# A change to a kernel

A Trainium2 kernel in raw Bass. Each change is traced through the code before it is run; then its result is given, and at the end why.

## The inputs

From the reference program:

~~~python
kernel_name = 'mk_hybrid_d1_jaxref_r8_7aa3c0'
~~~

The reference program's inputs, by name, type and shape:

~~~text
L0_attn_a_x: float32 [16, 256, 128]
L0_attn_a_Wqkv: float32 [128, 384]
L0_attn_a_bqkv: float32 [384]
L0_attn_a_Wproj: float32 [128, 128]
L0_attn_a_bproj: float32 [128]
L0_attn_b_ln_w: float32 [128]
L0_attn_b_ln_b: float32 [128]
L0_attn_b_W_in: float32 [128, 580]
L0_attn_b_dt_bias: float32 [4]
L0_attn_b_A_log: float32 [4]
L0_attn_b_D: float32 [4]
L0_attn_b_rms_w: float32 [256]
L0_attn_b_W_out: float32 [256, 128]
L0_ffn_norm1_w: float32 [128]
L0_ffn_norm2_w: float32 [128]
L0_ffn_Wq: float32 [128, 128]
L0_ffn_Wdkv: float32 [64, 128]
L0_ffn_Wuk: float32 [128, 64]
L0_ffn_Wuv: float32 [128, 64]
L0_ffn_Wo: float32 [128, 128]
L0_ffn_ln_g: float32 [64]
L0_ffn_ln_b: float32 [64]
L0_ffn_gate_w: float32 [4, 128]
L0_ffn_gate_b: float32 [4]
L0_ffn_W1: float32 [4, 512, 128]
L0_ffn_b1: float32 [4, 512]
L0_ffn_W2: float32 [4, 128, 512]
L0_ffn_b2: float32 [4, 128]
~~~

## The kernel

This version passes the check below. Parts that the changes do not touch are left out, as marked.

~~~python
from contextlib import ExitStack
import numpy as np
import concourse.bass as bass
from concourse import mybir
F32 = mybir.dt.float32
BF16 = mybir.dt.bfloat16
ALU = mybir.AluOpType
ACT = mybir.ActivationFunctionType
AX = mybir.AxisListType
P = 128
NB, T, C = 16, 256, 128
NT = T // P
H, HD = 16, 8
G, CL = 4, 4
LAT = 64
NE, DH = 4, 512
HC = DH // P
DI, DS, MH, MP = 256, 32, 4, 64
KQ = 9 * HD
KM = KQ + 3
UNITS = 12
YR = 2 * HD
V_PAIR, V_SECOND, V_WIDTH = 64, 32, 32
PR_RING = 6
SCALE = float(HD) ** -0.5
MASKED = -1e30
TOKENS = NB * T
TR = 256
REGION = TR + TOKENS
NTILE = TOKENS // TR + NE - 1
RW = 2 * C + 1
NO_TOKEN = 2 * TOKENS - 1
U32 = mybir.dt.uint32
# ... lines 34 to 37 left out
        self.layer, self.ring, self.m = layer, ring, n % ring
        self.x, self.n, self.use = loop(c, ring), loop(n, ring), loop(n // ring, 1)
        self.use_before = loop((n - 1) // ring, 1)
def batch(layer, it, c, ring, count=NB):
    return Batch(layer, it, c, ring, count)
def done(b, d, per):
    return (b.n - d + 1) * per
def wait(eng, sem, value):
    if value is None or (isinstance(value, int) and value <= 0):
        return
    eng.wait_ge(sem, value)
def bf16_bits(v):
    return (np.ascontiguousarray(v, dtype=np.float32).view(np.uint32) >> 16).astype(np.uint16)
def constants():
# ... lines 52 to 74 left out
    part = np.zeros((3, 2))
# ... lines 76 to 134 left out
def program(nc, x_in, w, out, layers="AFSF"):
    with ExitStack() as ctx:
        def sb(name, shape, dt=F32):
            return ctx.enter_context(nc.sbuf_tensor(name, shape, dt))
        def sem(name):
            return ctx.enter_context(nc.semaphore(name))
        bank = [ctx.enter_context(nc.psum_tensor(f"bank{i}", [P, 512], F32)) for i in range(8)]
        X = sb("X", [P, NB * T])
        X1 = sb("X1", [P, NB * T])
        W = {}
# ... lines 145 to 151 left out
        ident = W["c_ident"]
# ... lines 153 to 163 left out
        rs = sb("rs", [P, 8, 4])
        XN = sb("XN", [P, 4 * P])
        HT = sb("HT", [P, 2, 512])
# ... lines 167 to 184 left out
        PR = sb("PR", [P, PR_RING, 512])
        YO = sb("YO", [P, NT * H * HD])
        rec = sb("rec", [P, NT * H])
        YT = sb("YT", [P, T])
        bias_r = X1[0:3, 0:NBIAS]
        bias_hi = X1[0:3, NBIAS:NBIAS * 3 // 2].bitcast(BF16)
        bias_mid = X1[0:3, NBIAS * 3 // 2:NBIAS * 2].bitcast(BF16)
        LG = sb("LG", [P, 16])
        gmax = sb("gmax", [P, 2, 4])
        geq = sb("geq", [P, 2, 16])
        OH = sb("OH", [P, 2, 16])
        k32 = [k[:, :].bitcast(F32) for k in k_tiles]
        HID = [q[:, :].bitcast(F32)[:, 0:HC * TR].rearrange("p (c t) -> p c t", c=HC) for q in q_tiles[0:2]]
        WC = [k32[1][:, 0:2 * DH], k32[1][:, 2 * DH:], k32[2][:, 0:2 * DH]]
# ... lines 199 to 213 stand in the diff
        from_e = sb("from_e", [P, NE + 1, NTILE])
        of_e = sb("of_e", [P, NE, NTILE])
        at_e = sb("at_e", [P, NE, NTILE])
        tile_f = sb("tile_f", [P, 2, NTILE])
        tile_u = sb("tile_u", [P, 2, NTILE], U32)
        YE = sb("YE", [P, 2, 512])
        rows_dram = nc.dram_tensor("rows_dram", (NE * REGION, RW), F32).ap()
        x_mid = nc.dram_tensor("x_mid", (TOKENS, C), F32).ap()
        YS = YE[:, 0, :]
        q_dram = nc.dram_tensor("q_dram", (3, 3, HD, H, T), BF16).ap()
        k_dram = nc.dram_tensor("k_dram", (3, HD, 3, H, T), BF16).ap()
        a_dram = nc.dram_tensor("a_dram", (3, H, 3 * HD * G, 64), F32).ap()
        names = """settled ones_rows early_loaded rest_loaded x_loaded x_rest_loaded const_set v_ones bias_split a_exp
            scores_ready score_maxed max_split max_T max_rows
            st_ready exps_done pv_done y_copied y_turned y_reciprocal y_normed y_T y_T_copied y_projected resid_added
            x_bn x_moments rstd_steps x_normed xT_ready hT_ready
            lat_ready q_ready lat_bn lat_moments lat_rstd lat_normed latT_psum latT_ready k_ready v_ready
            rope_product roped_sum v_copied part_hi part_rest part_mid part_lo
            a_proj a_v_ordered a_evac_act a_evac_dve
            e_bn e_moments e_rstd e_normed e_xT e_hT e_logits e_route
            r_src r_first r_sums r_rank r_place r_counts r_table r_pads
            t_w t_T t_hT t_hid t_act t_dve t_y t_out x_back x_back_rest out_done""".split()
        S = {n: sem(n) for n in names}
# ... lines 237 to 244 stand in the diff
        N_LOADS = len(w)
        EARLY = ("a_w", "a_b", "c_ident", "bias_rows", "c_part", "rows", "c_identb", "c_masks", "a_wo")
        FIRST_LOAD = 2
        S_BANK, ST_BANK, YACC_BANK, Y_BANK = (3, 4), (0, 1), 5, 2
        def xcols(b):
            return bass.ds(b.x * T, T)
        def xtile(b, t):
            return bass.ds(b.x * T + t * P, P)
        def tile_order(ap):
            return ap.rearrange("p (g x c) -> p x g c", g=G, x=NT)
        def settle(eng):
            eng.sem_inc(S["settled"], 1)
# ... lines 257 to 260 left out
        def dve_stats(dve, kind, b):
            if kind == "A" and isinstance(b.x, int) and b.x == FIRST_LOAD:
                dve.wait_ge(S["x_rest_loaded"], 16)
            if b.layer == 1 and isinstance(b.x, int) and b.x < 3:
                dve.wait_ge(S["resid_added"], b.x + 1)
            wait(dve, S["rstd_steps"], cnt(kind, b, 2, 7, 0))
            wait(dve, S["x_normed"], cnt(kind, b, 2, 4, 0))
            for t in range(NT):
                dve.bn_stats(st[:, t, :], X[:, xtile(b, t)]).then_inc(S["x_bn"], 1)
# ... lines 270 to 275 left out
        def dve_bias_split(dve):
# ... lines 277 to 290 left out
            dve.tensor_copy(b2_rows[:, :].rearrange("p (e t c) -> p e t c", e=NE, t=4),
                            bias_parts[:, 0:NE * C].rearrange("p (e c) -> p e c", e=NE).unsqueeze(2)
                            .broadcast_to([3, NE, 4, C])).then_inc(s, 1)
# ... lines 294 to 296 left out
            dve.tensor_scalar(d_quarter[:, :], W["rows"][:, 28:32], 0.25, None, ALU.mult).then_inc(s, 1)
            dve.wait_ge(s, 9)
        def dve_norm(dve, kind, b):
# ... lines 300 to 302 left out
            for t in range(NT):
                dve.tensor_scalar(XN[:, t * P:(t + 1) * P], X[:, xtile(b, t)], mv[:, t, 0:1],
                                  rs[:, r, t:t + 1], ALU.subtract, ALU.mult).then_inc(S["x_normed"], 1)
            if kind == "M":
                for t in range(NT):
                    dve.tensor_scalar(X1[:, xtile(b, t)], X[:, xtile(b, t)], mv[:, t, 0:1],
                                      rs[:, 1, t:t + 1], ALU.subtract, ALU.mult).then_inc(S["x_normed"], 1)
        def dve_a_evac(dve, b):
            dve.wait_ge(S["a_proj"], b.x * 2 + 2)
            wait(dve, a_written[(b.m + 2) % 3], before_done(b, 16))
            for c in (2, 3):
                dve.tensor_scalar(QKVG[:, :].rearrange("p (t c) -> p c t", c=CL)[:, c, :],
                                  bank[6][0:96, (c - 2) * T:(c - 1) * T], W["a_b"][:, c:c + 1], None,
                                  ALU.add).then_inc(S["a_evac_dve"], 1)
        def dve_rope(dve, b, which):
            dve.wait_ge(S["q_ready" if which == 0 else "k_ready"], b.n - NB + 1)
            wait(dve, S["roped_sum"], (b.n - NB) * 2 + which)
            dve.tensor_tensor(roped[:, which, :], bank[7][:, :], W["c_rope"][:, :],
                              ALU.mult).then_inc(S["rope_product"], 1)
            dve.wait_ge(S["rope_product"], (b.n - NB) * 2 + which + 1)
            wait(dve, S["part_rest"], b.n * 2)
            wait(dve, S["part_hi"], b.n * 2)
            dve.tensor_tensor(RT[:, which, :], roped[:, which, 0:T], roped[:, which, T:2 * T],
                              ALU.add).then_inc(S["roped_sum"], 1)
# ... lines 327 to 357 left out
        def dve_max(dve, b, u):
            dve.wait_ge(S["scores_ready"], b.n * UNITS + u + 1)
# ... lines 360 to 362 left out
            src = bank[S_BANK[u % 2]]
            if j < 2:
                h = head(q, 2 * j)
                dve.tensor_reduce(NM[:, b.m, h:h + 3:2, 1], src[:, :].rearrange("p (h k) -> p h k", h=2),
                                  AX.X, ALU.max, negate=True).then_inc(S["score_maxed"], 1)
            else:
                dve.tensor_reduce(NM[:, b.m, head(q, 0):head(q, 0) + 7:2, 0], src[:, :].rearrange("p (h k) -> p h k", h=4),
                                  AX.X, ALU.max, negate=True).then_inc(S["score_maxed"], 1)
        def dve_y(dve, b):
            dve.wait_ge(S["y_turned"], b.n + 1)
            src = bank[Y_BANK][:, :].rearrange("p (m c) -> p m c", c=YR)
            dve.reciprocal(rec[:, :], src[:, :, HD]).then_inc(S["y_reciprocal"], 1)
# ... lines 375 to 379 left out
        def dve_resid(dve, kind, b):
            dve.wait_ge(S["y_projected"], b.n + 1)
            dst = X if kind == "A" else X1
            dve.tensor_tensor(dst[:, xcols(b)], dst[:, xcols(b)], bank[Y_BANK][:, T:2 * T],
                              ALU.add).then_inc(S["resid_added"], 1)
        def pool_rstd(pool, kind, b):
            pool.wait_ge(S["x_moments"], b.n * 2 + 2)
            s0 = cnt(kind, b, 2, 7, 0)
            wait(pool, S["x_normed"], cnt(kind, b, 2, 4, 0))
# ... lines 389 to 396 left out
        def rstd_chain(pool, s, s0, var, rs, n, double):
            r = lambda k: rs[:, k, 0:n]
            settle(pool)
            pool.tensor_scalar(r(0), var, 1e-5, None, ALU.add).then_inc(s, 1)
# ... lines 401 to 413 left out
            pool.tensor_scalar(r(4), r(3), 1e-6, None, ALU.add).then_inc(s, 1)
# ... lines 415 to 420 left out
        def pool_lat_rstd(pool, b):
# ... lines 422 to 425 left out
            pool.tensor_scalar(lrs[:, 0, :], lmv[:, :, 1], 1e-5, None, ALU.add).then_inc(S["lat_rstd"], 1)
# ... lines 427 to 435 left out
        def pool_a_v(pool, b):
            pool.wait_ge(a_loaded[b.m], b.use * 48 + 48)
# ... lines 438 to 441 left out
        def pool_max_split(pool, b):
            nm = NM[:, b.m, :, :].rearrange("p h x -> p (h x)")
            pool.wait_ge(S["score_maxed"], (b.n + 1) * UNITS)
# ... lines 445 to 482 left out
        def act_v(act, kind, b):
# ... lines 484 to 487 left out
            src = bank[6 if kind == "M" else 7][:, 0:T].rearrange("p (m d) -> p m d", d=HD)
            src = src.rearrange("p (m s) d -> p m s d", s=2)
            dst = v_places(b.m)[:, :, :, 0:HD]
# ... lines 491 to 517 left out
        def act_y_T(act, kind, b):
            act.wait_ge(S["y_T"], b.n + 1)
            wait(act, S["y_projected"], b.n)
            for t in range(NT):
                src, dst = bank[Y_BANK][:, t * P:(t + 1) * P], YT[:, t * P:(t + 1) * P]
                if kind == "A":
                    src = src.rearrange("p (g r c) -> p g r c", g=G, c=CL)
                    dst = dst.rearrange("p (r g c) -> p g r c", g=G, c=CL)
# ... lines 526 to 537 left out
        def pe_a_proj(pe, b):
            pe.wait_ge(S["hT_ready"], b.n + 1)
            wait(pe, S["v_copied"], b.n)
# ... lines 541 to 552 left out
        def pe_qlat(pe, b):
# ... lines 554 to 559 left out
            wait(pe, S["rope_product"], n * 2)
# ... lines 561 to 571 left out
        def pe_kv(pe, b):
            n = b.n - NB
            pe.wait_ge(S["latT_ready"], n + 1)
            pe.wait_ge(S["rope_product"], n * 2 + 1)
# ... lines 576 to 608 left out
        def pe_s(pe, kind, b, u):
            if u % (UNITS // 2) == 0:
                pe.wait_ge(qk_packed[b.m][u // (UNITS // 2)], b.use * 64 + 64)
            wait(pe, S["score_maxed"], b.n * UNITS + u - 1)
# ... lines 613 to 618 left out
        def pe_max_T(pe, kind, b):
            pe.wait_ge(S["max_split"], b.n * 4 + 4)
            wait(pe, S["max_rows"], b.n)
            if kind == "A":
                pe.wait_ge(S["a_evac_act"], min2(b.x + 3, NB) * 2)
                if isinstance(b.x, int) and b.x + 2 >= NB:
                    pe.wait_ge(S["rope_product"], (b.x + 2 - NB) * 2 + 1)
            else:
                pe.wait_ge(S["rope_product"], rope_count(b, 2))
            pe.transpose(bank[7][0:6 * H, 0:P // 2].bitcast(BF16),
                         NMP[:, :, :].rearrange("p a n -> p (a n)"), identb[:, :]).then_inc(S["max_T"], 1)
        def pe_st(pe, kind, b, u):
            if u == 0:
                pe.wait_ge(maxrow_landed[b.m], b.use * 16 + 16)
            wait(pe, S["exps_done"], b.n * UNITS + u - 1)
            score_unit(pe, b, u, 1, masks(kind, 1), KM, bank[ST_BANK[u % 2]], S["st_ready"])
        def pe_pv(pe, b, u):
# ... lines 636 to 638 left out
            if q == 0:
                pe.wait_ge(S["v_copied"], b.n + 1)
                wait(pe, S["y_copied"], b.n)
            pe.wait_ge(S["exps_done"], b.n * UNITS + u + 1)
            end = (q // 2 + 1) * T
            for key_tile, cols in ((0, T), (1, P)):
                for i in range(4):
                    h = head(q, i)
                    v, at = (u - 2 + i // 2, i % 2 * T) if key_tile == 0 else (u, i * P)
                    place = (key_tile * H + h) // 2 * V_PAIR + h % 2 * (V_SECOND - YR)
                    rows = slice(i * V_WIDTH, (i + 1) * V_WIDTH)
# ... lines 650 to 653 left out
        def pe_y_turn(pe, b):
            pe.wait_ge(S["y_copied"], b.n + 1)
            wait(pe, S["resid_added"], b.n)
# ... lines 657 to 666 left out
        def pe_project(pe, kind, b):
# ... lines 668 to 670 left out
            for t in range(NT):
                dst = bank[Y_BANK][:, T + t * P:T + (t + 1) * P]
# ... lines 673 to 690 left out
        def sp_a_in(sp, b):
            sp.wait_ge(a_written[b.m], b.use * 16 + 16)
            wait(sp, S["part_rest"], b.n * 2)
            wait(sp, S["k_ready_a"], b.x)
            src = a_dram[b.m].rearrange("h (o d g) t -> o h d (g t)", o=3, g=G)
            for op in range(3):
                sp.dma_start(RT[:, op, :], src[op]).then_inc(a_loaded[b.m], 16)
        def sp_parts(sp, b, op):
            for i, made in enumerate(("part_hi", "part_mid", "part_lo")):
                sp.wait_ge(S[made], b.n * 2 + op + 1)
                dst = q_dram[b.m, i] if op == 0 else k_dram[b.m, :, i]
                sp.dma_start(dst.rearrange("d h t -> h d t"), parts[:, op, i, :]).then_inc(parts_written[b.m][op], 16)
        def sp_pack(sp, b, op, half):
            sp.wait_ge(parts_written[b.m][op], b.use * 48 + 48)
# ... lines 705 to 707 left out
            if not isinstance(b.n, int) or b.n >= 3:
                sp.wait_ge(S["st_ready"], (b.n - 3) * UNITS + (half + 1) * UNITS // 2)
                settle(sp)
            cols = slice(half * H * T // 2, (half + 1) * H * T // 2)
            if op == 0:
                src = q_dram[b.m].rearrange("i d h t -> (i d) (h t)")[:, cols]
                sp.dma_start(q_tiles[b.m][0:KQ, cols], src.unsqueeze(1).broadcast_to(
                    [3 * HD, 3, H * T // 2])).then_inc(qk_packed[b.m][half], 16)
            else:
                src = k_dram[b.m].rearrange("d i h t -> (d i) (h t)")[:, cols]
                for i in range(3):
                    sp.dma_start(k_tiles[b.m][i * 3 * HD:(i + 1) * 3 * HD, cols],
                                 src).then_inc(qk_packed[b.m][half], 16)
        PHASES = ("st", "y_copy", "max_T", "prelude", "s", "max", "y_turn", "pv", "y", "y_T", "project")
        PRELUDE = {"M": {"stats": 0, "norm": 3.5, "T": 4.5, "proj": 5.5, "latnorm": 6, "hi0": 7.5, "split0": 7.5,
# ... lines 723 to 728 left out
        def batch_steps(kind):
            steps = [(tau, "prelude", step, 0) for step, tau in PRELUDE[kind].items()]
# ... lines 731 to 734 left out
            steps += [(last_s, "max", "max", 0), (last_s + 2.0, "max_T", "max_T", 0)]
            steps += [(last_pv + 0.5, "y_copy", "y_copy", 0), (last_pv + 2.0, "y_turn", "y_turn", 0),
                      (last_pv + 2.0, "y", "y", 0), (last_pv + 3.0, "y_T", "y_T", 0),
                      (last_pv + 4.0, "project", "project", 0)]
            return steps
        STEPS = {kind: batch_steps(kind) for kind in "AM"}
        def attention_slot(at):
            order = []
            for d in range(4, -1, -1):
                b = at(d)
                if b is None:
                    continue
                for tau, phase, step, u in STEPS["A" if b.layer == 0 else "M"]:
# ... lines 748 to 763 stand in the diff
                if layer == 1 and c == start + 1:
                    eng.wait_ge(S["resid_added"], NB)
                if layer == 0 and c == FIRST_LOAD:
                    eng.wait_ge(S["rest_loaded"], 16 * (N_LOADS - len(EARLY)))
                slot(None, c)
            with eng.Fori(0, (NB - 1 - loop) // 3) as it:
# ... lines 770 to 776 stand in the diff
                if first(kind, b, FIRST_LOAD):
                    dve_bias_split(dve)
            elif step == "norm":
                dve_norm(dve, kind, b)
            elif step == "proj" and kind == "A":
# ... lines 782 to 785 left out
            elif step == "latnorm" and kind == "M":
# ... lines 787 to 831 left out
        def pe_part(pe, kind, step, b, u):
# ... lines 833 to 852 left out
            elif step == "project":
# ... lines 854 to 858 left out
                sp_parts(sp, b, int(step[-1]))
            elif step[:4] == "pack":
                sp_pack(sp, b, int(step[4]), int(step[5]))
        S["k_ready_a"] = sem("a_v_ready")
        NU = NB // 2
# ... lines 864 to 873 stand in the diff
            dve.wait_ge(S["e_bn"], b.n * 4 + 4)
            settle(dve)
            for t in range(4):
                dve.bn_aggr(mv[:, t, :], st[:, t, :]).then_inc(S["e_moments"], 1)
# ... lines 878 to 883 stand in the diff
            pool.wait_ge(s, v + 1)
            settle(pool)
            pool.tensor_tensor(rs[:, 1, :], rs[:, 0, :], mv[:, :, 1], ALU.add).then_inc(s, 1)
            pool.wait_ge(s, v + 2)
            settle(pool)
            pool.tensor_scalar(rs[:, 2, :], rs[:, 1, :], 1e-6, None, ALU.add).then_inc(s, 1)
            pool.wait_ge(s, v + 3)
            settle(pool)
# ... lines 892 to 910 stand in the diff
            wait(act, S["e_logits"], done(b, 2, 1))
            act.activation(HT[:, b.m, :], bank[6][:, :], ACT.Identity,
# ... lines 913 to 919 stand in the diff
            mm.then_inc(S["e_logits"], 1)
        grp = lambda ap: ap.rearrange("p (t e) -> p t e", e=NE)
        def dve_e_route(dve, b):
            s, v = S["e_route"], b.n * 6
            wide = lambda ap: ap.unsqueeze(2).broadcast_to([P, 4, NE])
            dve.wait_ge(S["e_logits"], b.n + 1)
            wait(dve, S["r_rank"], b.n)
            dve.tensor_tensor(LG[:, :], bank[7][:, 0:16], W["rows"][:, 0:16], ALU.add).then_inc(s, 1)
            dve.wait_ge(s, v + 1)
            dve.tensor_reduce(gmax[:, 0, :], grp(LG[:, :]), AX.X, ALU.max).then_inc(s, 1)
            dve.wait_ge(s, v + 2)
            dve.tensor_tensor(grp(geq[:, 0, :]), grp(LG[:, :]), wide(gmax[:, 0, :]), ALU.is_equal).then_inc(s, 1)
            dve.wait_ge(s, v + 3)
            dve.tensor_tensor(geq[:, 1, :], geq[:, 0, :], W["c_rank"][:, :], ALU.mult).then_inc(s, 1)
            dve.wait_ge(s, v + 4)
            dve.tensor_reduce(gmax[:, 1, :], grp(geq[:, 1, :]), AX.X, ALU.max).then_inc(s, 1)
            dve.wait_ge(s, v + 5)
            dve.tensor_tensor(grp(OH[:, b.m, :]), grp(geq[:, 1, :]), wide(gmax[:, 1, :]), ALU.is_equal).then_inc(s, 1)
        def dve_e_sums(dve, b):
            s, v = S["r_sums"], b.n * 2
            dve.wait_ge(S["e_route"], b.n * 6 + 6)
            if b.x == 0:
                wait(dve, S["r_counts"], b.layer)
                dve.tensor_copy(OHS[:, 0, :], W["c_table"][:, BASE]).then_inc(S["r_first"], 1)
                dve.wait_ge(S["r_first"], b.layer + 1)
            dve.tensor_reduce(ohsum[:, :], OH[:, b.m, :].rearrange("p (t e) -> p e t", e=NE), AX.X,
                              ALU.add).then_inc(s, 1)
            dve.wait_ge(s, v + 1)
            dve.tensor_tensor(grp(OHS[:, 1 - b.m, :]), grp(OHS[:, b.m, :]),
                              ohsum[:, :].unsqueeze(1).broadcast_to([P, 4, NE]), ALU.add).then_inc(s, 1)
        def pe_e_rank(pe, b):
# ... lines 951 to 958 stand in the diff
                          skip_group_check=True)
            pe.matmul(dst[:, 0:16], ones[:, :], OHS[:, b.m, :], start=False, stop=True,
                      skip_group_check=True).then_inc(S["r_rank"], 1)
# ... lines 962 to 980 stand in the diff
            pe.matmul(bank[RANK_BANK][:, 0:NE], ones[:, :], OHS[:, 0, 0:NE], start=True,
                      stop=True).then_inc(S["r_counts"], 1)
        def dve_e_table(dve, f):
            s, c = S["r_table"], W["c_table"]
            counts, tiles, cum, before_e, top = (tab[:, i, :] for i in range(5))
# ... lines 986 to 990 left out
            over_t = lambda ap: ap.unsqueeze(2).broadcast_to([P, NE, NTILE])
            over_e = lambda ap: ap.unsqueeze(1).broadcast_to([P, NE, NTILE])
# ... lines 993 to 1008 left out
            then(dve.tensor_reduce(tile_f[:, 0, :], at_e[:, :, :].rearrange("p e j -> p j e"), AX.X, ALU.add))
            then(dve.tensor_reduce(tile_f[:, 1, :], from_e[:, 1:NE, :].rearrange("p e j -> p j e"), AX.X, ALU.add))
            then(dve.tensor_copy(tile_u[:, 0, :], tile_f[:, 0, :]))
            then(dve.tensor_copy(tile_u[:, 1, :], tile_f[:, 1, :]))
        def sp_e_pads(sp, f):
            if f > 0:
                return
            for e in range(NE):
                sp.dma_start(rows_dram[e * REGION:e * REGION + TR, :].rearrange("(t p) c -> p t c", p=P),
                             W["c_pad"][:, :].unsqueeze(1).broadcast_to([P, 2, RW])).then_inc(S["r_pads"], 16)
        def sp_t_load(sp, f, j):
            n = f * NTILE + j
# ... lines 1021 to 1033 stand in the diff
                act.wait_ge(S["r_table"], (f + 1) * TABLE_STEPS)
            e = act.value_load(tile_u[0:1, 1, j:j + 1], min_val=0, max_val=NE - 1)
            wait(act, S["t_y"], n - 2)
            act.activation(WC[n % 3], W["e_w12"][:, bass.ds(e * 2 * DH, 2 * DH)], ACT.Copy).then_inc(S["t_w"], 1)
            act.activation(b1c[:, n % 3, :], W["e_b1"][:, bass.ds(e * HC, HC)], ACT.Copy).then_inc(S["t_w"], 1)
# ... lines 1039 to 1048 stand in the diff
            act.wait_ge(S["t_T"], n + 1)
            wait(act, S["t_hid"], (n - 1) * HC)
            act.activation(HT[:, n % 2, 0:TR], bank[T_BANKS[n % 2]][:, 0:TR], ACT.Identity,
                           scale=W["cols"][:, 1:2]).then_inc(S["t_hT"], 1)
        def hid_place(n, i):
            return bank[HID_BANKS[n % 2][i // 2]][:, i % 2 * TR:(i % 2 + 1) * TR]
        def pe_t_hid(pe, f, j):
            n = f * NTILE + j
# ... lines 1057 to 1077 left out
        def pe_t_y(pe, f, j):
# ... lines 1079 to 1081 left out
            wait(pe, S["t_out"], n - 1)
            dst = bank[Y_BANKS[n % 2]]
            pe.matmul(dst[:, 0:2 * C], ones3[:, :], b2c[:, n % 3, :], start=True, stop=False, skip_group_check=True)
            for t in range(2):
                for i in range(HC):
                    mm = pe.matmul(dst[:, t * C:(t + 1) * C], HID[n % 2][:, i, t * P:(t + 1) * P],
                                   WC[n % 3][:, DH + i * P:DH + (i + 1) * P], start=False, stop=(i == HC - 1),
                                   skip_group_check=True)
            mm.then_inc(S["t_y"], 1)
        def dve_t_out(dve, f, j):
            n = f * NTILE + j
# ... lines 1093 to 1107 stand in the diff
            n = (f + 1) * NTILE
            for r in range(4):
                sp.wait_ge(t_sent[r], (n - r + 3) // 4 * 32)
            settle(sp)
            if f == last_e and layers[-1] == "F":
                return
            for lo, hi, landed in ((0, FIRST_LOAD, "x_back"), (FIRST_LOAD, NB, "x_back_rest")):
# ... lines 1115 to 1132 stand in the diff
            back(eng, f)
        def nothing(*args):
            pass
        def dve_r_part(dve, step, b):
            if step == "norm":
                dve_e_norm(dve, b)
            elif step == "route":
                dve_e_route(dve, b)
            elif step == "stats":
                dve_e_stats(dve, b)
            elif step == "sums":
# ... lines 1144 to 1217 left out
        DT_COLS, SSQ_COLS = slice(3 * P, 3 * P + NT * MH), slice(0, NT)
        CARRY_COLS = slice(3 * P + NT * MH, 3 * P + NT * MH + MH)
        RSTD_STEPS, DT_STEPS, L_STEPS = 10, 14, 6
        for n in """s_const s_bn s_moments s_rstd s_normed s_xup s_xT s_hT s_dt_ready s_bc s_x s_z s_eb s_ex s_ez s_dt1
                    s_dt2 s_u s_bcs s_bcr s_g s_gm s_silu_x s_silu_z s_sxt s_r s_seg s_carry s_l s_m s_y s_gate
                    s_square s_out s_ssq s_mean s_yr s_resid_added""".split():
            S[n] = sem(n)
# ... lines 1225 to 1244 left out
        def dve_s_stats(dve, b):
# ... lines 1246 to 1249 left out
            for t in range(NT):
                dve.bn_stats(st[:, b.m * NT + t, :], X[:, xtile(b, t)]).then_inc(S["s_bn"], 1)
# ... lines 1252 to 1255 left out
        def pool_s_rstd(pool, b):
# ... lines 1257 to 1259 left out
            pool.tensor_scalar(rs_x[:, b.m, 0, :], rs[:, 1, tok(b)], 1.0, None, ALU.add).then_inc(s, 1)
            pool.tensor_scalar(rs_x[:, b.m, 2, :], rs[:, 1, tok(b)], -1.0, None, ALU.mult).then_inc(s, 1)
# ... lines 1262 to 1264 left out
        def dve_s_norm(dve, b):
            dve.wait_ge(S["s_rstd"], b.n * RSTD_STEPS + 7)
            wait(dve, S["s_xT"], b.n)
            for t in range(NT):
                at = b.m * NT + t
                dve.tensor_scalar(XN[:, t * P:(t + 1) * P], X[:, xtile(b, t)], mv[:, at, 0:1],
                                  rs[:, 6, at:at + 1], ALU.subtract, ALU.mult).then_inc(S["s_normed"], 1)
# ... lines 1272 to 1292 left out
        def pe_s_dtp(pe, b):
# ... lines 1294 to 1297 left out
            for t in range(NT):
                dst = slice(DT_COLS.start + t * MH, DT_COLS.start + (t + 1) * MH)
# ... lines 1300 to 1362 left out
            dve.tensor_tensor(x, bank[G_BANK][:, DT_COLS], W["rows"][:, 16:24], ALU.add).then_inc(S["s_dt1"], 1)
# ... lines 1364 to 1450 left out
        def dve_s_m(dve, b, t):
            dve.wait_ge(S["s_gm"], b.n + 1)
            wait(dve, S["s_y"], b.n)
            dst, src, cols, n = ((M0, L0, slice(0, T), T), (M1, L1, slice(T, T + P), P))[t]
# ... lines 1455 to 1457 left out
        def pe_s_y(pe, b):
# ... lines 1459 to 1462 left out
            for k in range(2):
                rows = lambda i: slice(i * MP, (i + 1) * MP)
                at = lambda t: slice(k * T + t * P, k * T + (t + 1) * P)
# ... lines 1466 to 1499 left out
        def pe_s_ssq(pe, b):
# ... lines 1501 to 1503 left out
            for t in range(NT):
                at = SSQ_COLS.start + t
# ... lines 1506 to 1509 left out
        def dve_s_mean(dve, b):
            dve.wait_ge(S["s_ssq"], b.n + 1)
            wait(dve, S["s_yr"], b.n)
            dve.tensor_scalar(yrs[:, 0, :], bank[T_BANK][:, SSQ_COLS], 1.0 / DI, 1e-6, ALU.mult,
                              ALU.add).then_inc(S["s_mean"], 1)
# ... lines 1515 to 1519 left out
        def dve_s_resid(dve, b):
# ... lines 1521 to 1523 left out
            for t in range(NT):
                dve.scalar_tensor_tensor(X[:, xtile(b, t)], bank[T_BANK][:, T + t * P:T + (t + 1) * P],
                                         yrs[:, 1, t:t + 1], X[:, xtile(b, t)], ALU.mult,
                                         ALU.add).then_inc(S["s_resid_added"], 1)
        def mixer(eng, part):
            depth = max(d for _, d in MIXER_ORDER)
            first = (depth + 3) // 2 * 2
            def slot(it, c):
                for step, d in MIXER_ORDER:
                    if it is not None or 0 <= c - d < NB:
                        part(eng, step, batch(0, it, c - d, 2))
# ... lines 1535 to 1625 left out
        def before(eng, i):
            if i == 0:
                if eng is nc.tensor or eng is nc.scalar:
                    eng.wait_ge(S["early_loaded"], 16 * len(EARLY))
                eng.wait_ge(S["x_loaded"], 16)
                eng.wait_ge(S["const_set"], 3)
                return
            kind = layers[i - 1]
            if kind == "S":
                eng.wait_ge(S["s_resid_added"], 2 * NB)
                if eng is nc.gpsimd:
                    ones_rows(eng, 3)
                if i < len(layers):
                    eng.wait_ge(S["ones_rows"], 6)
            elif kind == "F":
                eng.wait_ge(S["x_back"], 16)
            else:
                eng.wait_ge(S["resid_added"], NB)
        def ones_rows(eng, n):
            for i in range(3):
                eng.memset(k_tiles[i][64:96, :], 1.0).then_inc(S["ones_rows"], 1)
                eng.wait_ge(S["ones_rows"], n + i + 1)
        def run(eng, att, exp, mix):
            f = 0
            for i, kind in enumerate(layers):
                if kind != "F" or layers[i - 1] != "A":
                    before(eng, i)
# ... lines 1653 to 1660 stand in the diff
                    mixer(eng, mix)
        block = ctx.enter_context(nc.Block())
        @block.sync
        def _(sp):
            def load_x(lo, hi, loaded):
                sp.dma_start(X[:, lo * T:hi * T].rearrange("p (t c) -> p t c", c=C),
                             x_in[lo:hi].rearrange("b (t p) c -> p (b t) c", p=P)).then_inc(loaded, 16)
            def load(k, loaded):
                v = w[k]
                if k in ("bias_rows", "rows"):
# ... lines 1671 to 1680 left out
            if layers[-1] != "F":
                before(sp, len(layers))
                sp.dma_start(out.rearrange("(t p) c -> p t c", p=P),
                             X[:, :].rearrange("p (t c) -> p t c", c=C)).then_inc(S["out_done"], 16)
                sp.wait_ge(S["out_done"], 16)
        @block.gpsimd
        def _(pool):
# ... lines 1688 to 1693 left out
        def _(dve):
            run(dve, dve_part, dve_e_part, dve_s_part)
        @block.scalar
        def _(act):
            act.wait_ge(S["early_loaded"], 16 * len(EARLY))
            act.activation(a_neg[:, :], W["rows"][:, 24:28], ACT.Exp).then_inc(S["a_exp"], 1)
            run(act, act_part, act_e_part, act_s_part)
        @block.tensor
        def _(pe):
# ... lines 1703 to 1720 left out
~~~

## The check

Each version is built for the chip and then run in the instruction-level simulator with its race detector on. The run must end, and the outputs must be finite and agree with the reference within bounds. A version can fail by a data race, a semaphore race, a deadlock, NaN or inf, wrong values, a read of memory that it has not written, or a refusal by the build. The simulator fills memory that was never written with NaN and refuses most reads of bytes that still belong to an earlier tile.

## Change 1, to the kernel above

~~~diff
--- before.py
+++ after.py
@@ -199,15 +199,16 @@
         b1c = sb("b1c", [P, 3, HC])
         b2c = sb("b2c", [3, 3, 2 * C], BF16)
         RES = k32[2][:, 2 * DH:].rearrange("p (r t c) -> p r t c", r=4, t=2)
-        ROWS = PR[:, :, :].rearrange("p a t -> p (a t)")[:, 0:8 * RW]
-        SRC = ROWS.rearrange("p (m t c) -> p m t c", m=2, t=4)
-        SRC_ID = ROWS.bitcast(U32).rearrange("p (m t c) -> p m t c", m=2, t=4)
-        IN = ROWS.rearrange("p (r t c) -> p r t c", r=4, t=2)
-        IN_ID = ROWS.bitcast(U32).rearrange("p (r t c) -> p r t c", r=4, t=2)
+        row_tile = sb("row_tile", [P, 16 * RW])
+        ROWS, ROWS_U = row_tile[:, :], row_tile[:, :].bitcast(U32)
+        SRC = ROWS.rearrange("p (m t c) -> p m t c", m=4, t=4)
+        SRC_ID = ROWS_U.rearrange("p (m t c) -> p m t c", m=4, t=4)
+        IN = ROWS.rearrange("p (r t c) -> p r t c", r=8, t=2)
+        IN_ID = ROWS_U.rearrange("p (r t c) -> p r t c", r=8, t=2)
         OHS = sb("OHS", [P, 2, 16])
         ohsum = sb("ohsum", [P, NE])
         place = sb("place", [P, 20])
-        place_u = sb("place_u", [P, 2, 4], U32)
+        place_u = sb("place_u", [P, 4, 4], U32)
         tab = sb("tab", [P, 5, NE])
         above = sb("above", [P, NE, 16])
         cum4 = sb("cum4", [P, NE, NE])
@@ -237,8 +238,8 @@
         parts_written = [[sem(f"parts_written{i}_{op}") for op in "qk"] for i in range(3)]
         qk_packed = [[sem(f"qk_packed{i}_{half}") for half in range(2)] for i in range(3)]
         maxrow_landed = [sem(f"maxrow_landed{i}") for i in range(3)]
-        r_sent = [sem(f"r_sent{i}") for i in range(2)]
-        t_in = [sem(f"t_in{i}") for i in range(4)]
+        r_sent = [sem(f"r_sent{i}") for i in range(4)]
+        t_in = [sem(f"t_in{i}") for i in range(8)]
         t_sent = [sem(f"t_sent{i}") for i in range(4)]
         a_written = [sem(f"a_written{i}") for i in range(3)]
         a_loaded = [sem(f"a_loaded{i}") for i in range(3)]
@@ -748,16 +749,22 @@
                     if tau // UNITS == d:
                         order.append((tau % UNITS, PHASES.index(phase), step, b, u))
             order.sort(key=lambda e: e[:2])
-            return [e[2:] for e in order]
-        def attention(eng, part, layer):
-            def slot(it, c):
+            return order
+        ROUTES = {0: (5, 10), 1: (3, 8), 2: (2, 7), 3: (6,)}
+        def attention(eng, part, layer, route_part=None):
+            def slot(it, c, routes=()):
+                routes, before_it = list(routes), sum(len(v) for k, v in ROUTES.items() if k < c - NB)
                 def at(d):
                     if it is None and not 0 <= c - d < NB:
                         if layer == 1 and c - d < 0:
                             return batch(0, None, c - d + NB, 3)
                         return batch(1, None, c - d - NB, 3) if layer == 0 and c - d >= NB else None
                     return batch(layer, it, c - d, 3)
-                for step, b, u in attention_slot(at):
+                for tau, _, step, b, u in attention_slot(at):
+                    while routes and routes[0] <= tau:
+                        route_slot(eng, route_part, layer - 1, before_it)
+                        routes.pop(0)
+                        before_it += 1
                     part(eng, "A" if b.layer == 0 else "M", step, b, u)
             start, loop = (3 if layer == 1 else 0), 6
             for c in range(start, loop):
@@ -770,7 +777,7 @@
                 for c in range(loop, loop + 3):
                     slot(it, c)
             for c in range(NB - 1, NB + (3 if layer == 0 else 4)):
-                slot(None, c)
+                slot(None, c, ROUTES.get(c - NB, ()) if layer > 0 else ())
         def dve_part(dve, kind, step, b, u):
             if step == "stats":
                 dve_stats(dve, kind, b)
@@ -864,10 +871,11 @@
         BASE, FIRST, BELOW, STEP = slice(0, 16), slice(16, 20), slice(20, 24), slice(24, 40)
         TRI, TILE, TILE_ROW = slice(40, 56), slice(56, 56 + NTILE), slice(56 + NTILE, 56 + 2 * NTILE)
         TABLE_STEPS = 17
-        HID_BANKS, T_BANKS, Y_BANKS, RANK_BANK = ((0, 1), (2, 5)), (6, 7), (3, 4), 5
+        HID_BANKS, T_BANKS, Y_BANKS, RANK_BANK = ((0, 1), (2, 5)), (6, 7), (3, 4), 7
         def e_cols(b, t=None):
             return bass.ds(b.x * 2 * T, 2 * T) if t is None else bass.ds(b.x * 2 * T + t * P, P)
         def dve_e_stats(dve, b):
+            dve.wait_ge(S["resid_added"], (b.layer + 1) * NB + 2 * b.x + 2)
             wait(dve, S["e_rstd"], b.n * 4)
             for t in range(4):
                 dve.bn_stats(st[:, t, :], X1[:, e_cols(b, t)]).then_inc(S["e_bn"], 1)
@@ -878,6 +886,8 @@
         def pool_e_rstd(pool, b):
             s, v = S["e_rstd"], b.n * 4
             pool.wait_ge(S["e_moments"], v + 4)
+            if b.x == 0:
+                pool.wait_ge(S["x_normed"], NB * 2 + (b.layer + 1) * NB * 4)
             wait(pool, S["e_normed"], v)
             settle(pool)
             pool.tensor_tensor(rs[:, 0, :], mv[:, :, 0], mv[:, :, 0], ALU.mult).then_inc(s, 1)
@@ -892,19 +902,22 @@
             pool.tensor_tensor(rs[:, 3, :], rs[:, 2, :], power[:, :], ALU.pow).then_inc(s, 1)
         def dve_e_norm(dve, b):
             dve.wait_ge(S["e_rstd"], b.n * 4 + 4)
-            wait(dve, r_sent[b.m], b.use * 64)
+            wait(dve, r_sent[b.n % 4], b.n // 4 * 64)
             for t in range(4):
-                dve.tensor_scalar(SRC[:, b.m, t, 0:C], X1[:, e_cols(b, t)], rs[:, 3, t:t + 1], None,
+                dve.tensor_scalar(SRC[:, b.n % 4, t, 0:C], X1[:, e_cols(b, t)], rs[:, 3, t:t + 1], None,
                                   ALU.mult).then_inc(S["e_normed"], 1)
         def dve_e_src(dve, b):
-            dve.tensor_tensor(SRC[:, b.m, :, C:2 * C], X[:, e_cols(b)].rearrange("p (t c) -> p t c", t=4),
+            dve.tensor_tensor(SRC[:, b.n % 4, :, C:2 * C], X[:, e_cols(b)].rearrange("p (t c) -> p t c", t=4),
                               X1[:, e_cols(b)].rearrange("p (t c) -> p t c", t=4), ALU.add).then_inc(S["r_src"], 1)
-            dve.tensor_copy(SRC_ID[:, b.m, :, 2 * C], W["c_ids"][:, b.x * 4:b.x * 4 + 4]).then_inc(S["r_src"], 1)
+            dve.tensor_copy(SRC_ID[:, b.n % 4, :, 2 * C], W["c_ids"][:, b.x * 4:b.x * 4 + 4]).then_inc(S["r_src"], 1)
         def pe_e_T(pe, b):
             pe.wait_ge(S["e_normed"], b.n * 4 + 4)
+            if b.x == 0:
+                pe.wait_ge(S["v_copied"], (b.layer + 2) * NB)
+                pe.wait_ge(S["rope_product"], (b.layer + 1) * NB * 2)
             wait(pe, S["e_hT"], b.n)
             for t in range(4):
-                mm = pe.transpose(bank[6][:, t * P:(t + 1) * P], SRC[:, b.m, t, 0:C], ident[:, :])
+                mm = pe.transpose(bank[6][:, t * P:(t + 1) * P], SRC[:, b.n % 4, t, 0:C], ident[:, :])
             mm.then_inc(S["e_xT"], 1)
         def act_e_hT(act, b):
             act.wait_ge(S["e_xT"], b.n + 1)
@@ -913,7 +926,7 @@
                            scale=W["cols"][:, 1:2]).then_inc(S["e_hT"], 1)
         def pe_e_gate(pe, b):
             pe.wait_ge(S["e_hT"], b.n + 1)
-            wait(pe, S["e_route"], b.n * 6)
+            wait(pe, S["r_place"], b.n * 3)
             for t in range(4):
                 mm = pe.matmul(bank[7][:, t * NE:(t + 1) * NE], HT[:, b.m, t * P:(t + 1) * P], W["e_gate"][:, :],
                                start=True, stop=True)
@@ -951,8 +964,7 @@
             pe.wait_ge(S["e_route"], b.n * 6 + 6)
             pe.wait_ge(S["r_first"], b.layer + 1)
             wait(pe, S["r_sums"], b.n * 2)
-            wait(pe, S["r_place"], b.n * 3)
-            dst, oh = bank[RANK_BANK], OH[:, b.m, :]
+            dst, oh = bank[RANK_BANK][:, 16:32], OH[:, b.m, :]
             pe.matmul(dst[:, 0:16], W["c_upto"][:, 0:P], oh, start=True, stop=False, skip_group_check=True)
             for t in range(1, 4):
                 pe.matmul(dst[:, t * NE:16], ones[:, :], oh[:, 0:16 - t * NE], start=False, stop=False,
@@ -962,19 +974,19 @@
         def dve_e_place(dve, b):
             s, v = S["r_place"], b.n * 3
             dve.wait_ge(S["r_rank"], b.n + 1)
-            dve.tensor_tensor(place[:, 0:16], bank[RANK_BANK][:, 0:16], OH[:, b.m, :], ALU.mult).then_inc(s, 1)
+            dve.tensor_tensor(place[:, 0:16], bank[RANK_BANK][:, 16:32], OH[:, b.m, :], ALU.mult).then_inc(s, 1)
             dve.wait_ge(s, v + 1)
             dve.tensor_reduce(place[:, 16:20], grp(place[:, 0:16]), AX.X, ALU.add).then_inc(s, 1)
             dve.wait_ge(s, v + 2)
-            dve.tensor_copy(place_u[:, b.m, :], place[:, 16:20]).then_inc(s, 1)
+            dve.tensor_copy(place_u[:, b.n % 4, :], place[:, 16:20]).then_inc(s, 1)
         def pool_e_send(pool, b):
             pool.wait_ge(S["e_normed"], b.n * 4 + 4)
             pool.wait_ge(S["r_src"], b.n * 2 + 2)
             pool.wait_ge(S["r_place"], b.n * 3 + 3)
             settle(pool)
             for t in range(4):
-                pool.indirect_dma_start(rows_dram[:, :], bass.IndirectOffsetOnAxis(place_u[:, b.m, t:t + 1], 0),
-                                        SRC[:, b.m, t, :], None).then_inc(r_sent[b.m], 16)
+                pool.indirect_dma_start(rows_dram[:, :], bass.IndirectOffsetOnAxis(place_u[:, b.n % 4, t:t + 1], 0),
+                                        SRC[:, b.n % 4, t, :], None).then_inc(r_sent[b.n % 4], 16)
         def pe_e_counts(pe, f):
             pe.wait_ge(S["r_sums"], (f + 1) * NU * 2)
             pe.wait_ge(S["r_place"], (f + 1) * NU * 3)
@@ -1021,13 +1033,13 @@
             if j == 0:
                 sp.wait_ge(S["r_table"], (f + 1) * TABLE_STEPS)
                 sp.wait_ge(S["r_pads"], 16 * NE)
-                for m in range(2):
-                    sp.wait_ge(r_sent[m], (f + 1) * NU // 2 * 64)
-            wait(sp, t_sent[n % 4], n // 4 * 32)
+                for m in range(4):
+                    sp.wait_ge(r_sent[m], (f + 1) * NU // 4 * 64)
+            wait(sp, t_sent[n % 4], (n // 4 - 1) * 32)
             settle(sp)
             row = sp.value_load(tile_u[0:1, 0, j:j + 1], min_val=0, max_val=NE * REGION - TR)
-            sp.dma_start(IN[:, n % 4, :, :],
-                         rows_dram[bass.ds(row, TR), :].rearrange("(t p) c -> p t c", p=P)).then_inc(t_in[n % 4], 16)
+            sp.dma_start(IN[:, n % 8, :, :],
+                         rows_dram[bass.ds(row, TR), :].rearrange("(t p) c -> p t c", p=P)).then_inc(t_in[n % 8], 16)
         def act_t_weights(act, f, j):
             n = f * NTILE + j
             if j == 0:
@@ -1039,10 +1051,10 @@
             act.activation(b2c[:, n % 3, :], b2_rows[:, bass.ds(e * 4 * C, 2 * C)], ACT.Copy).then_inc(S["t_w"], 1)
         def pe_t_T(pe, f, j):
             n = f * NTILE + j
-            pe.wait_ge(t_in[n % 4], (n // 4 + 1) * 16)
+            pe.wait_ge(t_in[n % 8], (n // 8 + 1) * 16)
             wait(pe, S["t_hT"], n - 1)
             for t in range(2):
-                mm = pe.transpose(bank[T_BANKS[n % 2]][:, t * P:(t + 1) * P], IN[:, n % 4, t, 0:C], ident[:, :])
+                mm = pe.transpose(bank[T_BANKS[n % 2]][:, t * P:(t + 1) * P], IN[:, n % 8, t, 0:C], ident[:, :])
             mm.then_inc(S["t_T"], 1)
         def act_t_hT(act, f, j):
             n = f * NTILE + j
@@ -1093,15 +1105,15 @@
             dve.wait_ge(S["t_y"], n + 1)
             wait(dve, t_sent[n % 4], n // 4 * 32)
             dve.tensor_tensor(RES[:, n % 4, :, :], bank[Y_BANKS[n % 2]][:, 0:2 * C].rearrange("p (t c) -> p t c", t=2),
-                              IN[:, n % 4, :, C:2 * C], ALU.add).then_inc(S["t_out"], 1)
+                              IN[:, n % 8, :, C:2 * C], ALU.add).then_inc(S["t_out"], 1)
         def pool_t_send(pool, f, j):
             n = f * NTILE + j
             pool.wait_ge(S["t_out"], n + 1)
-            pool.wait_ge(t_in[n % 4], (n // 4 + 1) * 16)
+            pool.wait_ge(t_in[n % 8], (n // 8 + 1) * 16)
             settle(pool)
             dst = out if f == last_e and layers[-1] == "F" else x_mid
             for t in range(2):
-                pool.indirect_dma_start(dst[:, :], bass.IndirectOffsetOnAxis(IN_ID[:, n % 4, t, 2 * C:], 0),
+                pool.indirect_dma_start(dst[:, :], bass.IndirectOffsetOnAxis(IN_ID[:, n % 8, t, 2 * C:], 0),
                                         RES[:, n % 4, t, :], None, bounds_check=TOKENS - 1,
                                         oob_is_err=False).then_inc(t_sent[n % 4], 16)
         def sp_t_back(sp, f):
@@ -1115,18 +1127,22 @@
                 sp.dma_start(X[:, lo * T:hi * T].rearrange("p (t c) -> p t c", c=C),
                              x_mid[lo * T:hi * T, :].rearrange("(t p) c -> p t c", p=P)).then_inc(S[landed], 16)
         last_e = layers.count("F") - 1
-        ROUTE_ORDER = (("norm", 1), ("T", 1), ("hT", 1), ("route", 2), ("rank", 2), ("gate", 1), ("stats", 0), ("rstd", 0),
-                       ("sums", 2), ("place", 2), ("src", 1), ("send", 2))
-        TILE_ORDER = (("load", -2), ("weights", -1), ("hid", 0), ("relu", 0), ("T", -1), ("hT", -1), ("y", 1), ("out", 1),
+        ROUTE_ORDER = (("norm", 1), ("T", 1), ("hT", 1), ("route", 2), ("rank", 2), ("stats", 0), ("rstd", 0),
+                       ("sums", 2), ("place", 2), ("gate", 1), ("src", 1), ("send", 2))
+        ROUTE_SLOTS = NU + 2
+        TILE_ORDER = (("load", -4), ("weights", -1), ("hid", 0), ("relu", 0), ("T", -1), ("hT", -1), ("y", 1), ("out", 1),
                       ("send", 1))
+        def route_slot(eng, route_part, f, k):
+            for step, d in ROUTE_ORDER:
+                if 0 <= k - d < NU:
+                    route_part(eng, step, batch(f, None, k - d, 2, NU))
         def experts(eng, part, f):
             route_part, tile_part, counts, back = part
-            for k in range(NU + 2):
-                for step, d in ROUTE_ORDER:
-                    if 0 <= k - d < NU:
-                        route_part(eng, step, batch(f, None, k - d, 2, NU))
+            for k in range(sum(len(v) for v in ROUTES.values()), ROUTE_SLOTS):
+                route_slot(eng, route_part, f, k)
+            eng.wait_ge(S["resid_added"], (f + 2) * NB)
             counts(eng, f)
-            for k in range(-2, NTILE + 1):
+            for k in range(-4, NTILE + 1):
                 for step, d in TILE_ORDER:
                     if 0 <= k - d < NTILE:
                         tile_part(eng, step, f, k - d)
@@ -1653,8 +1669,7 @@
                 if kind == "A":
                     attention(eng, att, 0)
                 elif kind == "F":
-                    attention(eng, att, f + 1)
-                    eng.wait_ge(S["resid_added"], (f + 2) * NB)
+                    attention(eng, att, f + 1, exp[0])
                     experts(eng, exp, f)
                     f += 1
                 else:
~~~

### Trace

**1. The hunks, in order.**
- `row_tile` `[P, 16*RW]` replaces the `PR` alias. `SRC` goes to 4 slots, `IN` to 8, `place_u` to 4.
- `r_sent` grows to 4 semaphores, `t_in` to 8.
- `attention` gains `ROUTES` and emits `route_slot` between steps of the tail slots c = 16..19 for layers above 0.
- `RANK_BANK` moves from 5 to 7, and rank output moves to columns 16:32.
- New waits: `resid_added` in `dve_e_stats`, `x_normed` in `pool_e_rstd`, `v_copied` and `rope_product` in `pe_e_T`. `pe_e_gate` now waits `r_place`.
- Sends and loads use `n % 4` and `n % 8`, and the load lead goes from -2 to -4.
- `ROUTE_ORDER` places gate after place. `experts` does only the remaining route slots.
- `run` passes `exp[0]`, and the `resid_added` wait moves behind the remaining route slots.

**2. Rings.** `row_tile` has 16*257 = 4112 words, which is 16448 bytes per partition. `SRC` needs 4*4*257 = 4112 and `IN` needs 8*2*257 = 4112, so both views fit exactly. The SBUF total cannot be formed from the printed lines.
NU = 8, so each `r_sent[m]` gets 2*64 = 128 per f, and `NU // 4 * 64` = 128 agrees. At n = 4 the norm waits `r_sent[0]` for 64, which is the one earlier send of slot 0. Load n = 8 waits `t_sent[0]` for (2-1)*32 = 32, which is tile 0 sent. At n = 18 it waits `t_sent[2]` for 96, covering tiles 2, 6 and 10, and slot 2 last held tile 10. The rings hold.

**3. Residual input.** Does `dve_e_stats` read X1 before it is final? With f = 0 and x = 0 it waits for 16+2 = 18, so batches 0 and 1 of layer 1 are added. With x = 7 it waits for 32. `e_src` adds X and X1 of the same columns after stats of that iteration. The line `dve.wait_ge(S["resid_added"], (b.layer + 1) * NB + 2 * b.x + 2)` closes it.

**4. Shared statistics and HT.** `rs` is last read by the attention norms. The count is 32 for the A layer plus 64 per M layer, and 96 for f = 0 matches `NB * 2 + (b.layer + 1) * NB * 4`. The wait closes `rs`.
For HT and bank 6, `pe_e_T` waits `v_copied` to 32, so the last projections are finished before `act_e_hT` can overwrite HT.

**5. Skipped slots?** `while routes and routes[0] <= tau` emits a slot only if a step at or past that tau follows. For c = 19 the only batch is 15 at d = 4, so some step with tau at least 54 is needed. `project` at `last_pv + 4.0` is the late one; the value of `last_pv` stands in left-out lines. Taking the schedule as fitted, `last_pv` is at least 50.

**6. Bank 7 users during the tail.** Gate writes `bank[7][:, t * NE:(t + 1) * NE]`, columns 0:16. Rank writes columns 16:32 of the same bank. The attention still writes bank 7 here: `pe.transpose(bank[7][0:6 * H, 0:P // 2].bitcast(BF16), ...)` covers partitions 0..95 and fp32 columns 0..63. Formerly all route steps followed the end of attention, so the two never met.

**7. When is the last `max_T`?** For kind A, `pe_max_T` waits `a_evac_act` for `min2(b.x + 3, NB) * 2`, which needs the projection of batch b+2 already issued. That puts `max_T` past tau 24. The M branch waits `rope_count(b, 2)`, whose body is unseen, but the argument 2 points to the same distance. For batch 15 this means c = 17 or later.

**8. When are gate logits alive?** Slot k runs gate for iteration k-1 and route for iteration k-2, so logits wait in bank 7 from one slot to the next.
- Slot 1 at c = 16, tau 10 writes gate 0; slot 2 at c = 17, tau 3 reads it by `dve.tensor_tensor(LG[:, :], bank[7][:, 0:16], ...)`.
- Slot 2 writes gate 1, read in slot 3 at c = 17, tau 8.
- Slot 3 writes gate 2, read in slot 4 at c = 18, tau 2.

From c = 16, tau 10 onward, logits are always pending between slots. To miss them, `max_T` of batch 15 would have to lie below tau 22, against step 7.

**9. Does anything hold `max_T` back?** Its waits are `max_split`, `max_rows` and the rope or evacuation counts. None names `e_route`. PE issues gate, then `max_T`, with the logits unread. The PSUM page of the Trainium skill states that matmuls complete in program order, and that a transpose of 2-byte elements overwrites and never accumulates. So logits on partitions 0..95 become bf16 pairs of row maxima.

**10. The opposite direction.** Can gate destroy an unread `max_T` result? Gate waits `e_hT`, hence `e_xT` and `e_normed` of the same slot. Those come from ACT and DVE after their earlier steps, so a copy of `max_T` on either engine is finished. That side is ordered. Within a slot, rank waits `e_route`, and gate waits `r_place` of the previous iteration, so those bank 7 accesses are ordered too.

**11. Race or ordered corruption?** The later `e_route` read waits only `e_logits`, satisfied before `max_T`. If DVE copies `max_rows`, or a `dve_y` or `dve_resid` in between waits on later PE work, the read is ordered after the overwrite and takes wrong logits. If ACT copies and no such step intervenes, PE write and DVE read of one bank are unordered. The copying engine is in left-out lines. The project step's `dve.wait_ge(S["y_projected"], b.n + 1)` lies late in the slot, at mod-12 tau 6 or beyond, and probably gives the order.

**12. Weighing.** The fault expected is gate logits in bank 7 overwritten by a remaining `max_T`. Tokens on 96 partitions of an iteration would then be routed by maxima, giving finite wrong expert outputs. An unordered PSUM access is the near alternative. A pass would need an earlier `max_T` position than the waits suggest. Wrong values is the forecast.

Verdict before the run: it gives wrong values (chance of passing: 24 in 100).

### Result

The version failed with a data race.

~~~text
PsumBankConflict: PSUM bank conflict (core 0): PE WRITE(bank7) and the earlier DVE READ(bank7) both use PSUM bank 7, partitions 0-31, and nothing orders them: the earlier instruction is DVE instruction #1080 and engine PE is only synchronized with DVE instructions through #1074.
Prior Instruction I-6808 : DVE TensorTensor wait:S[r_rank]>=1 out=[dt.float32@LG_set:[[16, 128], [1, 16]]] in=[dt.float32@bank7_set:[[512, 128], [1, 16]], dt.float32@w_rows_set:[[32, 128], [1, 16]]] op=AluOpType.add  update:S[e_route]++1
Current Instruction I-18260 :  PE Matmult wait:S[rope_product]>=32 out=[dt.bfloat16@bank7_set:[[1024, 96], [1, 128]]] in=[dt.bfloat16@w_c_identb_set:[[128, 128], [1, 128]], dt.bfloat16@NMP_set:[[96, 128], [1, 96]]] start_tensor_calc=True stop_tensor_calc=True is_transpose=True tile_size=(128, 128) tile_position=(0, 0)  update:S[max_T]++1
~~~

## Trying a fix

Steps 8 and 9 found this fault. The matmul on `max_T` writes `bank7` in the gap after slot 2 wrote gate 1; the prior DVE #1080, waiting `r_rank` >= 1, is the route read of iteration 1, and PE knows DVE only through #1074. A repair must start gating after the last `max_T`.

~~~diff
--- before.py
+++ after.py
@@ -751,5 +751,5 @@
             order.sort(key=lambda e: e[:2])
             return order
-        ROUTES = {0: (5, 10), 1: (3, 8), 2: (2, 7), 3: (6,)}
+        ROUTES = {0: (5,), 1: (8, 10), 2: (2, 7), 3: (6,)}
         def attention(eng, part, layer, route_part=None):
             def slot(it, c, routes=()):
~~~

Slot 0 touches no PSUM. The first gate now falls in slot 1 at c = 17, tau 8; the message places the last `max_T` before that point, since PE had not yet reached the `e_normed` wait of the old slot there. Gate waits `e_hT`, so the row-maximum copy is finished. Six slots stay overlapped, four follow in `experts`. Risks are a likely but unseen `max_T` distance of two slots, and a later hidden fault. Chance of passing: 72 in 100.

The patched version deadlocked.

~~~text
DeadlockException: Deadlock detected!
simulate(): machine quiescent with 5 timeline(s) still parked — deadlock:
  Core 0: PL waits for DVE, DVE waits for PL.
  The program has branches, so an instruction said to be still to come may never run.
  Core 0: PL is stuck at I-3261 (EventSemaphore, just before kernel.py:893): e_moments (Sem154) is 20 and must be >= 28. DVE I-6926 (BNStatsAggregate, kernel.py:885) would add 1, but comes 18 instructions after I-6900, where DVE is stuck; 35 more instructions would add to it.
  Core 0: DVE is stuck at I-6900 (EventSemaphore, just before kernel.py:907): e_rstd (Sem155) is 20 and must be >= 24. PL I-3262 (TensorTensor, kernel.py:893) would add 1, but comes 1 instruction after I-3261, where PL is stuck; 35 more instructions would add to it.
[cut]
~~~

### A second try, on top of the first

The bank 7 conflict no longer shows; a fault it hid does. Pool waits `e_moments` >= 28, the `v + 4` of iteration 6, and DVE waits `e_rstd` >= 24, the norm of iteration 5. Both counts are 20, so iterations 0 to 4 ran and neither engine issued stats or rstd of iteration 5. That is slot 5, the single entry at tau 6 of c = 19: five slots come before it, and `experts` resumes at 6. `while routes and routes[0] <= tau` emits a slot only in front of a later step; batch 15 likely has none left at tau 54 or more, so the entry is dropped although `experts` counts it. Change 1 had the same entry. The repair can emit leftover entries when the steps end, which keeps the count right for any schedule.

~~~diff
--- before.py
+++ after.py
@@ -767,4 +767,8 @@
                         before_it += 1
                     part(eng, "A" if b.layer == 0 else "M", step, b, u)
+                while routes:
+                    route_slot(eng, route_part, layer - 1, before_it)
+                    routes.pop(0)
+                    before_it += 1
             start, loop = (3 if layer == 1 else 0), 6
             for c in range(start, loop):
~~~

Every listed entry is now emitted once, in the same place on every engine, so slots 0 to 5 run in the tail and 6 to 9 in `experts`. Slot 5 needs `resid_added` only for batches 10 and 11, which are long done. The run had already passed the earlier slots. What remains is the untested part behind it: bank 7 in the last slots, the eight-deep `IN` ring with lead -4, and the second expert layer. Chance of passing: 77 in 100.

The patched version passed the check.

The pass bears out both patches together: the gate slots after `max_T` and the loop that emits leftovers. The patched version was not run on a chip. It cures both faults, but gives up the overlap at c = 16, tau 10 and c = 17, tau 3. "A repair must start gating after the last `max_T`" is too strong: another bank that nothing else uses, or a read of the logits ordered before `max_T`, would also serve. "so the row-maximum copy is finished" guesses at left-out lines, and "Six slots stay overlapped" was false: the first patch emits five of them, and the leftover loop puts the sixth behind the last attention step.

## Why change 1 failed

The rule, from the PSUM page and the message: two engines need an ordering per bank and quadrant. PE's next cover for the logits read is `pe.wait_ge(S["e_route"], b.n * 6 + 6)` in `pe_e_rank`, which stands in the read's own slot, after this `max_T`. The waits of `max_T` reach DVE through `max_split` and `rope_product`, and neither follows the read. Before the change, routing began only after attention and `eng.wait_ge(S["resid_added"], (f + 2) * NB)`, so the two never met.

The second rule: a step list merged into another by position needs either a drain when the other list ends or every position at or before the other list's last step, where the code after it counts every entry as issued. Before the change `experts` ran every slot itself, from 0, so none could be dropped.

On a chip, overlap raises `PSUM_COLLISION`, and a late DVE would read overwritten logits (not run).

The trace in hindsight. Steps 6 to 9 reached the right pair of instructions and the missing `e_route` wait. Step 9 then went too far: "So logits on partitions 0..95 become bf16 pairs" takes the write to come first, though only one of two orders does that. Step 11 chose the ordered case from `dve.wait_ge(S["y_projected"], b.n + 1)`, without showing that it stands between `max_T` and the read. The printed waits of `pe_max_T` and `dve_e_route` already pointed to the verdict: neither covers the other's access, so an unordered pair was the default. Step 11's "waits only `e_logits`" also leaves out the `r_rank` wait that the message shows; it changes nothing, since PE issues rank 0 before gate 1 and so before this `max_T`.

Step 5 asked the right question, what the `while` needs at c = 19, and then answered it by "Taking the schedule as fitted". The first try's deadlock shows that it did not fit: the entry at tau 6 was dropped, so batch 15 has no step at tau 54 or later. Step 11's place for the project step, "at mod-12 tau 6 or beyond", rested on the same assumption and loses its ground with it. Step 10 called the opposite direction ordered, but it assumes that the copy of the row maxima stands before the route slot, in lines that are left out. The patched version still rests on that order, and its pass is evidence for it.

To carry over. When routing steps are interleaved into another phase, check each PSUM value left unread between slots against every other access to that bank and quadrant. Treat accesses by two engines as a race unless waits, direct or through other engines, order them, before arguing which comes first. A write over the value must also come after its read. Check as well that every slot is emitted even when no host step follows it.
